# A change to a kernel

A Trainium2 kernel in raw Bass. Each change is traced through the code before it is run; then its result is given, and at the end why.

## The inputs

From the reference program:

~~~python
kernel_name = 'mk_adj_preln_d4_adj_r2_9f3f6d'
~~~

The reference program's inputs, by name, type and shape:

~~~text
x: float32 [8, 1024, 64]
adj: float32 [1024, 1024]
L0_gnn_H: float32 [1024, 64]
L0_gnn_W: float32 [64, 64]
L0_gnn_W_ind: float32 [64, 64]
L0_gnn_a_node: float32 [64]
L0_gnn_a_gn: float32 [64]
L0_gnn_a_ge: float32 [64]
L0_gnn_fcW: float32 [64, 128]
L0_gnn_fcb: float32 [128]
L0_gnn_av: float32 [128]
L1_gnn_W: float32 [64, 64]
L1_gnn_a: float32 [128]
L2_gnn_net_params: float32 [8192]
L3_gnn_Wh: float32 [8, 64, 128]
L3_gnn_bh: float32 [8, 128]
L3_gnn_W_out: float32 [1024, 64]
L3_gnn_b_out: float32 [64]
~~~

## The kernel

This version passes the check below. Parts that the changes do not touch are left out, as marked.

~~~python
from contextlib import ExitStack, contextmanager
import concourse.bass as bass
from concourse import mybir
ALU = mybir.AluOpType
ACT = mybir.ActivationFunctionType
F32 = mybir.dt.float32
F32R = mybir.dt.float32r
BF16 = mybir.dt.bfloat16
AX = mybir.AxisListType.X
P = 128
B, N, F = 8, 1024, 64
NT = N // P
HALF = N // 2
QUARTER = N // 4
HEADS, HID = 8, 128
# ... lines 16 to 20 left out
    def __init__(self, eng, sem, base=0):
        self.eng, self.sem, self.base, self.n = eng, sem, base, 0
# ... lines 23 to 28 left out
    before = nc.snapshot_sems()
# ... lines 30 to 34 left out
def layer_norm(nc, m, name, g):
    with ExitStack() as ctx:
# ... lines 37 to 50 left out
        loaded = nc.alloc_semaphore(name + "_loaded")
# ... lines 52 to 57 left out
        def _(sp):
            sp.wait_ge(cleared, len(g.clear))
            for place, src in g.loads:
                sp.dma_start(place, src).then_inc(loaded, 16)
            sp.wait_ge(loaded, 16 * len(g.loads))
        @block.vector
        def _(dve):
            link = Chain(dve, step)
            for q in range(parts):
                r = slice(q * rp, (q + 1) * rp)
                link(dve.tensor_reduce(mean[:, r], x[:, r, :], AX, ALU.add))
                link(dve.tensor_scalar(mean[:, r], mean[:, r], 1.0 / F, None, ALU.mult))
                dve.tensor_tensor(h[:, r, :], x[:, r, :],
                                  mean[:, r].unsqueeze(2).to_broadcast([P, rp, F]),
                                  ALU.subtract).then_inc(centred, 1)
            for q in range(parts):
                r = slice(q * rp, (q + 1) * rp)
                dve.wait_ge(squared, q + 1)
                ins = dve.tensor_reduce(var[:, r], sq[:, r, :], AX, ALU.add)
                link(ins)
            dve.tensor_scalar(var[:], var[:], 1.0 / F, EPS, ALU.mult, ALU.add).then_inc(var_ready, 1)
# ... lines 79 to 81 left out
            dve.scalar_tensor_tensor(out=h, in0=h, scalar=0.0,
                                     in1=var[:].unsqueeze(2).to_broadcast([P, rows, F]),
                                     op0=ALU.max, op1=ALU.mult)
        @block.scalar
        def _(act):
            for q in range(parts):
                r = slice(q * rp, (q + 1) * rp)
# ... lines 89 to 92 left out
def attention_pipeline(nc, m, ctx, name, vector_tiles):
    a = Mem()
    a.vector_tiles = vector_tiles
    def sb(n, shape, dt=F32):
        return ctx.enter_context(nc.sbuf_tensor(f"{name}_{n}", shape, dt))
    def sem(n):
        return nc.alloc_semaphore(f"{name}_{n}")
# ... lines 100 to 104 left out
    a.row_inv = sb("row_inv", [P, 2, NT])
    a.inv_cols = sb("inv_cols", [P, HALF])
    a.z = sb("z", [P, 2, HALF])
# ... lines 108 to 113 left out
    a.inv_ready = sem("inv_ready")
    a.inv_turned = sem("inv_turned")
    a.inv_copied = sem("inv_copied")
    a.z_ready = sem("z_ready")
    a.z_normed = sem("z_normed")
    return a
def pe_turn(pe, m, a, g, t, first):
    pe.wait_ge(a.exp_ready, g * NT + t + 1)
    for half in range(2):
        if not (first and t == 0):
            pe.wait_ge(a.copied[half], g * NT + t)
        for k in range(4):
            j = half * 4 + k
            ins = pe.transpose(m.ps_turn[:, half, k * P:(k + 1) * P],
                               a.weights[:, t % 3, j * P:(j + 1) * P], m.ident[:])
        ins.then_inc(a.turned[half], 1)
def pe_inverse_rows(pe, m, a, g, par):
    pe.wait_ge(a.inv_ready, g + 1)
    for t in range(NT):
        side, col = t // 2 % 2, t // 4 * QUARTER + t % 2 * P
        ins = pe.matmul(m.ps_misc[side * F:(side + 1) * F, 1, col:col + P],
                        a.row_inv[:, par, t:t + 1].to_broadcast([P, F]), m.ident[:],
                        start=True, stop=True)
    ins.then_inc(a.inv_turned, 1)
def pe_values(pe, m, a, g, half, js, values):
# ... lines 139 to 141 left out
    for j in js:
        for side in range(2):
            i = half * HALF + side * QUARTER
# ... lines 145 to 147 left out
    if half == 1 and js[-1] == NT - 1:
        ins.then_inc(a.z_ready, 1)
# ... lines 150 to 153 left out
def dve_mask(dve, m, a, g, par, t, scores, mask, first, alone=False):
# ... lines 155 to 159 left out
    dve.tensor_tensor_reduce(a.masked[:, t % 2, :], scores, mask, -1.0, HUGE, ALU.add, ALU.min,
# ... lines 161 to 167 left out
def dve_inverse(dve, m, a, g, par):
    dve.wait_ge(a.exp_ready, g * NT + NT)
    dve.reciprocal(a.row_inv[:, par, :], a.row_sum[:, par, :]).then_inc(a.inv_ready, 1)
def dve_normalise(dve, m, a, g, par):
    dve.wait_ge(a.z_ready, g + 1)
    dve.wait_ge(a.inv_copied, g + 1)
    dve.tensor_tensor(a.z[:, par, :], m.ps_misc[:, 0, :], a.inv_cols[:], ALU.mult)\
       .then_inc(a.z_normed, 1)
def act_exp(act, m, a, g, par, t, first):
# ... lines 177 to 179 left out
    act.activation(a.weights[:, t % 3, :], a.masked[:, t % 2, :], ACT.Exp, scale=-1.0,
# ... lines 181 to 193 left out
def split(nc, ctx, name, shape):
    return (ctx.enter_context(nc.sbuf_tensor(name + "_hi", shape, F32R)),
            ctx.enter_context(nc.sbuf_tensor(name + "_lo", shape, F32R)))
def empty_rows(nc, m):
    with ExitStack() as ctx:
# ... lines 199 to 212 left out
        def _(dve):
# ... lines 214 to 220 left out
            dve.tensor_scalar(sign[:], top[:], 0.0, -1.0, ALU.is_gt, ALU.mult).then_inc(found, 1)
            dve.wait_ge(found, 2)
            dve.wait_ge(counted, 1)
            dve.scalar_tensor_tensor(out=m.row_scale[:], in0=m.ps_score[:, 0, 0:NT * B]
                                     .rearrange("p (t b) -> p t b", b=B), scalar=0.0,
                                     in1=sign[:], op0=ALU.is_gt, op1=ALU.mult)
            dve.wait_ge(turned, 1)
            dve.tensor_scalar(m.marks[:], m.ps_score[:, 1, :], ZERO_COL, None, ALU.mult)
        @block.tensor
        def _(pe):
# ... lines 231 to 237 left out
            for t in range(NT):
                ins = pe.matmul(m.ps_score[:, 1, t * P:(t + 1) * P], zero[:, t, :], m.ident[:],
                                start=True, stop=True)
            ins.then_inc(turned, 1)
def last_attention(nc, m, w, d, x_saved):
    name = "hid"
    HEAD_UNITS = B * HEADS
    UNITS = HEAD_UNITS + B
    TILES = UNITS * NT
    Q = 32
    NB = N // Q
    RING = 4
    with ExitStack() as ctx:
        def sb(n, shape, dt=F32):
            return ctx.enter_context(nc.sbuf_tensor(f"{name}_{n}", shape, dt))
        def sem(n):
            return nc.alloc_semaphore(f"{name}_{n}")
# ... lines 255 to 263 left out
        row_inv = sb("row_inv", [P, 2, NT])
        inv_cols = sb("inv_cols", [P, P, NT])
        z = sb("z", [P, N])
        hidden = sb("hidden", [P, N])
        share = sb("share", [P, HALF])
        inv_rows = nc.dram_tensor("hid_inv_rows", (2, P, NT), F32).ap()
        row_space = nc.dram_tensor("hid_row_space", (2 * B, N, F), F32).ap()
        mark_rows = nc.dram_tensor("hid_mark_rows", (B, N), F32).ap()
        masks = sb("masks", [P, 2, N], BF16)
        x_in = wz[:].rearrange("p h d -> p (h d)").rearrange("p (k t f) -> p k t f", k=2, f=F)
        col_mask = sb("col_mask", [P, 2, N], BF16)
        col_flag = sb("col_flag", [P, B, NT], BF16)
# ... lines 276 to 283 stand in the diff
        gram_split = sem("gram_split")
        x_copied = sem("x_copied")
        rows_loaded = sem("rows_loaded")
        out_rows_loaded = sem("out_rows_loaded")
        weights_loaded = sem("weights_loaded")
        rows_saved = sem("rows_saved")
# ... lines 290 to 305 left out
        z_ready = sem("z_ready")
        z_normed = sem("z_normed")
        inv_ready = sem("inv_ready")
# ... lines 309 to 311 left out
        hidden_read = sem("hidden_read")
        hidden_done = sem("hidden_done")
        out_ready = sem("out_ready")
        out_taken = sem("out_taken")
        out_added = sem("out_added")
        rows_turned = sem("rows_turned")
        rows_back = sem("rows_back")
        flag_step = sem("flag_step")
        flags_ready = sem("flags_ready")
# ... lines 321 to 329 stand in the diff
        stored = sem("stored")
        def wide(lo):
            return m.ps_low[:, lo:lo + 2, :].rearrange("p a n -> p (a n)")
        def y_banks(g):
            return 0 if g == 0 else 2
        def prep_bank(n, k):
            return k if n == 0 else 1
        def batch_of(g):
            return g // HEADS if g < HEAD_UNITS else g - HEAD_UNITS
        def turn_back(p):
            if p % HEADS == 2 and HEADS < p < HEAD_UNITS + HEADS:
                return p // HEADS - 1
            return None
# ... lines 343 to 360 stand in the diff
                             allow_slow_non_contiguous=True).then_inc(col_stored, 16)
            def spread_flags(b):
                sp.wait_ge(col_stored, 16 * (b + 1))
                if b >= 2:
                    sp.wait_ge(mask_built, (b - 1) * NT)
                sp.dma_start(col_mask[:, b % 2, :],
                             col_rows[b].rearrange("(a n) -> a n", a=1).to_broadcast([P, N]))\
                    .then_inc(col_spread, 16)
            def load_x(b):
                if b >= 2:
                    sp.wait_ge(stored, 16 * (b - 1))
                else:
                    sp.wait_ge(hidden_ready, HEAD_UNITS)
                sp.dma_start(x_in[:, b % 2, :, :],
                             x_saved.rearrange("p (t b f) -> p t b f", b=B, f=F)[:, :, b, :])\
                    .then_inc(x_in_loaded, 16)
            def store(b):
                sp.wait_ge(final_ready, b + 1)
                sp.dma_start(d["out"][:, :, b, :], x_in[:, b % 2, :, :]).then_inc(stored, 16)
            def load_marks(b):
                sp.dma_start(m.marks[:], mark_rows[b].rearrange("(a n) -> a n", a=1).to_broadcast([P, N]))\
                  .then_inc(marks_loaded, 16)
            sp.dma_start(mark_rows, m.marks[0:B, :]).then_inc(marks_stored, 16)
            for place, src in w.loads:
                sp.dma_start(place, src).then_inc(weights_loaded, 16)
# ... lines 386 to 395 stand in the diff
                    if g:
                        sp.wait_ge(z_normed, g)
                    sp.dma_start(inv_cols[:].rearrange("p i t -> p (i t)"),
                                 inv_rows[g % 2].rearrange("(a p) t -> a (p t)", a=1).to_broadcast([P, N]))\
                        .then_inc(inv_spread, 16)
                if g % HEADS == HEADS - 3 and g // HEADS + 1 < B:
                    sp.wait_ge(y_split, g + 3)
                    load_marks(g // HEADS + 1)
# ... lines 404 to 420 stand in the diff
                if HEAD_UNITS <= g < UNITS:
                    load_x(g - HEAD_UNITS)
                if HEAD_UNITS - 3 <= g < UNITS - 3:
                    spread_flags(g - HEAD_UNITS + 3)
            sp.wait_ge(stored, 16 * B)
        @block.tensor
        def _(pe):
            def turn_rows(n, part, bank):
                for k in range(4):
                    t = 4 * part + k
                    for c in range(2):
                        ins = pe.matmul(m.ps_low[c * F:(c + 1) * F, bank, k * P:(k + 1) * P],
                                        m.h[:, t, n, :], m.ident[:], start=True, stop=True)
                return ins
            def rows_of_out(b):
                pe.wait_ge(out_added, (HEADS - 1) * (b + 1))
                for t in range(NT):
                    c, k = t // 2, t % 2
                    ins = pe.matmul(m.ps_low[k * F:(k + 1) * F, 1, c * P:(c + 1) * P], m.h[:, t, b, :],
                                    m.ident[:], start=True, stop=True)
                ins.then_inc(rows_turned, 1)
            def project(g):
                if g >= HEAD_UNITS:
                    pe.wait_ge(rows_back, g - HEAD_UNITS + 1)
# ... lines 445 to 448 left out
                for half in range(2):
                    for k in range(2):
                        ins = pe.matmul(m.ps_low[:, y_banks(g) + half, :], gram[k][:, g % HEADS, :],
                                        xs[:, g // HEADS % 2, half * HALF:(half + 1) * HALF],
                                        start=(k == 0), stop=(k == 1))
                ins.then_inc(y_ready, 1)
            def score(i):
# ... lines 456 to 462 left out
                for half in range(2):
                    for k in range(2):
                        ins = pe.matmul(m.ps_score[:, i % 2, half * HALF:(half + 1) * HALF],
                                        xs[:, batch_of(g) % 2, t * P:(t + 1) * P],
                                        y[g % 2][k][:, half * HALF:(half + 1) * HALF],
                                        start=(k == 0), stop=(k == 1))
                ins.then_inc(scores_ready, 1)
            def values(g, part):
                if part == 0:
                    if g >= HEAD_UNITS:
                        pe.wait_ge(out_rows_loaded, 16 * P // Q * (g - HEAD_UNITS + 1))
                    elif g % HEADS == 0:
                        pe.wait_ge(rows_loaded, 16 * P // Q * (g // HEADS + 1))
                    pe.wait_ge(tile_turned, (g + 1) * NT)
                    if g:
                        pe.wait_ge(hidden_read, g)
                    if g + 2 < UNITS:
                        pe.wait_ge(y_copied, g + 3)
                for b in range(part * NB // 4, (part + 1) * NB // 4):
                    c = b % 2
                    for a in range(P // Q):
                        ins = pe.matmul(m.ps_low[c * F:(c + 1) * F, a, 0:NT * Q],
                                        x_rep[a * Q:(a + 1) * Q, batch_of(g) % 2, b, :],
                                        weights_t[a * Q:(a + 1) * Q, g % 2, b, :, :],
# ... lines 487 to 489 left out
            def head_out(g):
                pe.wait_ge(z_normed, g + 1)
                if g:
                    pe.wait_ge(out_taken, g)
                for half in range(2):
                    ins = pe.matmul(m.ps_low[:, half, :], wz[:, g % HEADS, :],
# ... lines 496 to 509 stand in the diff
                pe.wait_ge(z_ready, g + 2)
                for half in range(2):
                    ins = pe.matmul(m.ps_low[half * F:(half + 1) * F, 0, :], wo[:, g % HEADS, :],
                                    hidden[:, half * HALF:(half + 1) * HALF],
                                    start=True, stop=True)
                ins.then_inc(out_ready, 1)
# ... lines 516 to 519 left out
            for h in range(HEADS):
# ... lines 521 to 523 left out
                pe.matmul(m.ps_low[:, h % 2, 0:P], w2, w2, start=True, stop=True).then_inc(gram_ready, 1)
# ... lines 525 to 529 left out
            for g in range(UNITS + 2):
                n, u = g // HEADS + 1, g % HEADS
                for t in range(NT):
                    if g * NT + t + 2 < TILES:
                        score(g * NT + t + 2)
                    if t == 0:
                        if n < B and u in (4, 5):
                            pe.wait_ge(x_split, 2 * n + u - 3)
                        if g and turn_back(g - 1) is not None:
                            pe.wait_ge(rows_back, turn_back(g - 1) + 1)
# ... lines 540 to 543 left out
                    if 2 <= t < 6 and 1 <= g <= UNITS:
                        values(g - 1, t - 2)
                    if t == 6 and n < B and u in (3, 4):
                        pe.wait_ge(z_ready, g)
                        turn_rows(n, u - 3, prep_bank(n, u - 3)).then_inc(x_turned, 1)
                    if t == 6 and turn_back(g) is not None:
                        pe.wait_ge(z_ready, g)
                        rows_of_out(turn_back(g))
                    if t == 6 and 2 <= g < HEAD_UNITS + 2:
                        project_out(g - 2)
                    if t == 7 and g + 2 < UNITS:
                        if g:
                            pe.wait_ge(z_ready, g)
# ... lines 557 to 560 left out
        def _(dve):
            def split_rows(n, part):
                dve.wait_ge(x_hi_ready, 2 * n + part + 1)
                cols = slice(part * HALF, (part + 1) * HALF)
                dve.tensor_tensor(xs[F:P, n % 2, cols], m.ps_low[F:P, prep_bank(n, part), :],
                                  xs[F:P, n % 2, cols], ALU.subtract).then_inc(x_split, 1)
            def find_largest(b):
                dve.wait_ge(rows_back, b + 1)
                dve.tensor_reduce(largest[:, b, :], m.h[:, :, b, :], AX, ALU.max, apply_absolute_value=True)\
                   .then_inc(flag_step, 1)
            def build_mask(i):
                b, t = i // NT - HEAD_UNITS, i % NT
                if t == 0:
                    dve.wait_ge(col_spread, 16 * (b + 1))
# ... lines 575 to 578 left out
            def mask_tile(i):
# ... lines 580 to 583 left out
                if g < HEAD_UNITS:
                    mask, scale = m.mask[:, t, :], m.row_scale[:, t, g // HEADS:g // HEADS + 1]
                else:
                    b = g - HEAD_UNITS
                    dve.wait_ge(mask_built, b * NT + t + 1)
                    mask, scale = masks[:, t % 2, :], row_flag[:, b, t:t + 1]
                dve.tensor_tensor_reduce(ring[:, i % RING, :], m.ps_score[:, i % 2, :], mask, scale, HUGE,
                                         ALU.add, ALU.min,
                                         neg_max[:, g % 2, t:t + 1]).then_inc(masked_ready, 1)
            def turn_tile(i):
                g, t = i // NT, i % NT
                dve.wait_ge(exp_ready, i + 1)
                if t == 0 and g >= 2:
                    dve.wait_ge(values_ready, g - 1)
                dve.transpose(weights_t[:, g % 2, :, t, :],
                              ring[:, i % RING, :].rearrange("p (b j) -> p b j", j=Q)).then_inc(tile_turned, 1)
            def leaky(g):
                dve.wait_ge(hidden_read, g + 1)
# ... lines 602 to 610 stand in the diff
                dve.wait_ge(gram_hi, h + 1)
                dve.tensor_tensor(gram[1][:, h, :], m.ps_low[:, h % 2, 0:P], gram[0][:, h, :],
                                  ALU.subtract).then_inc(gram_split, 1)
            dve.wait_ge(x_copied, 16)
            mask_tile(0)
            mask_tile(1)
            for g in range(UNITS + 2):
                n, u = g // HEADS + 1, g % HEADS
                for t in range(NT):
# ... lines 620 to 626 left out
                    if t == 1 and 1 <= g <= UNITS:
# ... lines 628 to 630 left out
                    if t == 1 and g and turn_back(g - 1) is not None:
                        find_largest(turn_back(g - 1))
# ... lines 633 to 635 left out
        def _(act):
            def round_rows(n, part):
                act.wait_ge(x_turned, 2 * n + part + 1)
                act.copy(xs[:, n % 2, part * HALF:(part + 1) * HALF],
                         m.ps_low[:, prep_bank(n, part), :]).then_inc(x_hi_ready, 1)
            def round_y(g):
# ... lines 642 to 645 left out
                if g >= HEAD_UNITS:
                    act.copy(xs[0:F, g % 2, :], m.ps_low[0:F, 2:4, :].rearrange("p a n -> p (a n)"))
# ... lines 648 to 654 left out
            def exp_tile(i):
                g, t = i // NT, i % NT
                act.wait_ge(masked_ready, i + 1)
                act.activation(ring[:, i % RING, :], ring[:, i % RING, :], ACT.Exp, scale=-1.0,
                               bias=neg_max[:, g % 2, t:t + 1],
                               accum_out=row_sum[:, g % 2, t:t + 1]).then_inc(exp_ready, 1)
            def copy_z(g):
# ... lines 662 to 664 left out
                act.copy(z[:].rearrange("p (t a j) -> p a t j", t=NT, a=P // Q),
                         m.ps_low[:, :, 0:NT * Q].rearrange("p a (t j) -> p a t j", j=Q)).then_inc(z_ready, 1)
            def activate(g):
# ... lines 668 to 670 left out
                act.activation(hidden[:], wide(0), ACT.Identity, bias=bias[:, g % HEADS:g % HEADS + 1])\
                   .then_inc(hidden_read, 1)
            def final_activate(g):
                b = g - HEAD_UNITS
                act.wait_ge(hidden_ready, g + 1)
                act.wait_ge(out_ready, HEAD_UNITS)
# ... lines 677 to 684 stand in the diff
                if adds > 0:
                    act.wait_ge(out_added, adds)
                if g % HEADS == 0:
                    act.copy(m.h[:, :, g // HEADS, :], m.ps_low[:, 0, :].rearrange("p (t f) -> p t f", f=F))\
                        .then_inc(out_taken, 1)
                else:
                    act.copy(share[:], m.ps_low[:, 0, :]).then_inc(out_taken, 1)
            def take_rows(b):
                act.wait_ge(rows_turned, b + 1)
                act.copy(m.h[:, :, b, :].rearrange("p (h c) f -> p h c f", h=2),
                         m.ps_low[:, 1, :].rearrange("p (c h f) -> p h c f", h=2, f=F)).then_inc(rows_back, 1)
            round_rows(0, 0)
            round_rows(0, 1)
            for h in range(HEADS):
                act.wait_ge(gram_ready, h + 1)
                act.copy(gram[0][:, h, :], m.ps_low[:, h % 2, 0:P]).then_inc(gram_hi, 1)
# ... lines 701 to 703 left out
            for g in range(UNITS + 2):
                n, u = g // HEADS + 1, g % HEADS
                for t in range(NT):
                    if g < UNITS:
                        exp_tile(g * NT + t)
                    if t == 0 and g + 1 < UNITS:
# ... lines 710 to 714 left out
                    if t == 3 and HEAD_UNITS <= g + 1 < UNITS:
                        copy_lo(g + 1)
                    if t == 6 and 1 <= g <= UNITS:
# ... lines 718 to 720 left out
                    if t == 6 and turn_back(g) is not None:
                        take_rows(turn_back(g))
                    if t == 6 and n < B and u in (3, 4):
                        round_rows(n, u - 3)
                    if t == 7 and g + 2 < UNITS:
                        round_y(g + 2)
        @block.gpsimd
        def _(pool):
            def split_y(g):
                pool.wait_ge(y_copied, g + 1)
                pool.wait_ge(y_hi, g + 1)
                if g >= HEAD_UNITS:
                    pool.tensor_tensor(y[g % 2][1][:], y_wide[:], y[g % 2][0][:], ALU.subtract)\
# ... lines 734 to 737 left out
                pool.tensor_tensor(y_wide[:], y_wide[:], y[g % 2][0][:], ALU.subtract).then_inc(y_lo, 1)
                pool.wait_ge(y_lo, g + 1)
                pool.tensor_tensor(y[g % 2][1][:], y_wide[:], m.marks[:], ALU.add).then_inc(y_split, 1)
            def normalise(g):
                pool.wait_ge(z_ready, g + 1)
                pool.wait_ge(inv_spread, 16 * (g + 1))
                rows = z[:].rearrange("p (t i) -> p t i", t=NT)
                pool.tensor_tensor(rows, rows, inv_cols[:].rearrange("p i t -> p t i"), ALU.mult)\
                    .then_inc(z_normed, 1)
            def add_out(g):
                if g % HEADS == 0:
                    return
                adds = g - g // HEADS - 1
                pool.wait_ge(out_taken, g + 1)
                if adds > 0:
                    pool.wait_ge(out_added, adds)
# ... lines 754 to 768 stand in the diff
                    .then_inc(flags_ready, 1)
                pool.tensor_scalar(row_flag[:, b, :], largest[:, b, :], 0.0, -1.0, ALU.is_gt, ALU.mult)\
                    .then_inc(flags_ready, 1)
            def add_x(g):
                b = g - HEAD_UNITS
                link = Chain(pool, final_step, b)
                pool.wait_ge(hidden_read, g + 1)
                pool.wait_ge(x_in_loaded, 16 * (b + 1))
# ... lines 777 to 794 stand in the diff
def project(nc, m, ctx, name, weight, width, dests):
    turned = ctx.enter_context(nc.sbuf_tensor(name + "_turned", [P, B // 2, N], F32))
    ready = nc.alloc_semaphore(name + "_ready")
    copied = nc.alloc_semaphore(name + "_copied")
    done = nc.alloc_semaphore(name + "_done")
    taken = [nc.alloc_semaphore(f"{name}_taken{i}") for i in range(2)]
    with ExitStack() as inner:
# ... lines 802 to 804 left out
        def _(pe):
            for q in range(B // 2):
                if q >= 2:
                    pe.wait_ge(copied, q - 1)
                for t in range(NT):
                    ins = pe.transpose(m.ps_score[:, q % 2, t * P:(t + 1) * P],
                                       m.h[:, t, 2 * q:2 * q + 2, :].rearrange("p a f -> p (a f)"),
                                       m.ident[:])
# ... lines 813 to 842 left out
def mix(nc, m, ctx, name, values, finish, act_finish=None):
# ... lines 844 to 848 left out
    with ExitStack() as inner:
# ... lines 850 to 869 left out
        def _(dve):
            for t in range(NT):
                dve.wait_ge(rounded, t + 1)
                dve.tensor_tensor(lo[:, t, :], values(t), hi[:, t, :], ALU.subtract).then_inc(parted, 1)
# ... lines 874 to 876 left out
class Weights:
    def __init__(self, nc, ctx, name):
        self.nc, self.ctx, self.name, self.clear, self.loads = nc, ctx, name, [], []
    def buffer(self, n, shape):
        return self.ctx.enter_context(self.nc.sbuf_tensor(f"{self.name}_{n}", shape, F32))
# ... lines 882 to 935 left out
def graph_layer(nc, m, g):
    with ExitStack() as ctx:
        for r in range(2):
            with ExitStack() as part:
# ... lines 940 to 942 left out
                def finish(dve, t, ps):
# ... lines 944 to 947 left out
                    return dve.scalar_tensor_tensor(out=x, in0=ps, scalar=0.0, in1=x,
                                                    op0=ALU.max, op1=ALU.add)
                mix(nc, m, part, f"gl{r}_m", lambda t: zw[:, t, :, :].rearrange("p b f -> p (b f)"), finish)
def graph_attention_layer(nc, m, g):
    name = "gat"
    with ExitStack() as ctx:
        def sb(n, shape, dt=F32):
            return ctx.enter_context(nc.sbuf_tensor(f"{name}_{n}", shape, dt))
        def sem(n):
            return nc.alloc_semaphore(f"{name}_{n}")
# ... lines 958 to 961 left out
        with ExitStack() as prep:
# ... lines 963 to 966 left out
            def _(pe):
                rows = w_rows[:].rearrange("o a f -> o (a f)")
                pe.matmul(m.ps_misc[:, 0, 0:P], rows, a_cols[:, 1:2].to_broadcast([F, P]),
# ... lines 970 to 973 left out
            def _(dve):
# ... lines 975 to 977 left out
                for k in range(2):
                    half = slice(k * F, (k + 1) * F)
# ... lines 980 to 987 left out
        z_exp = sb("z_exp", [P, HALF])
# ... lines 989 to 998 left out
        def _(pe):
# ... lines 1000 to 1014 left out
            for u in range(B):
# ... lines 1016 to 1028 left out
                if u:
                    pe.wait_ge(a.z_normed, u)
# ... lines 1031 to 1036 left out
        def _(act):
# ... lines 1038 to 1047 left out
            def exp_z(u):
                act.wait_ge(a.z_normed, u + 1)
# ... lines 1050 to 1072 left out
        def _(dve):
# ... lines 1074 to 1084 left out
            def add(u):
# ... lines 1086 to 1110 left out
def hypergraph_layer(nc, m, g):
    name = "hyp"
    EN = F
    with ExitStack() as ctx:
        def sb(n, shape, dt=F32):
            return ctx.enter_context(nc.sbuf_tensor(f"{name}_{n}", shape, dt))
# ... lines 1117 to 1120 left out
        ones = sb("ones", [P, P])
# ... lines 1122 to 1138 left out
        with ExitStack() as part:
            def psb(n, shape, dt=F32):
                return part.enter_context(nc.sbuf_tensor(f"{name}_{n}", shape, dt))
            def sem(n):
                return nc.alloc_semaphore(f"{name}_{n}")
# ... lines 1144 to 1156 left out
            def _(pe):
# ... lines 1158 to 1163 left out
                for half in range(2):
                    cols = slice(half * HALF, (half + 1) * HALF)
# ... lines 1166 to 1170 left out
                for half in range(2):
                    cols = slice(half * HALF, (half + 1) * HALF)
# ... lines 1173 to 1203 left out
        with ExitStack() as part:
# ... lines 1205 to 1208 left out
            def psb(n, shape, dt=F32):
                return part.enter_context(nc.sbuf_tensor(f"{name}_{n}", shape, dt))
            def sem(n):
                return nc.alloc_semaphore(f"{name}_{n}")
# ... lines 1213 to 1224 left out
            def _(pe):
                def spread_scores(b):
                    if b >= 2:
                        pe.wait_ge(copied, b - 1)
                    for half in range(2):
                        cols = slice(half * HALF, (half + 1) * HALF)
# ... lines 1231 to 1289 left out
            def _(dve):
# ... lines 1291 to 1300 left out
                def scale(b):
                    dve.wait_ge(summed, b + 1)
                    dve.tensor_scalar(edge_rows[:, b, :], m.ps_misc[:, b % 2, 0:F],
                                      row_sum[:, b:b + 1], None, ALU.mult).then_inc(scaled, 1)
# ... lines 1305 to 1321 left out
        with ExitStack() as part:
            def psb(n, shape, dt=F32):
                return part.enter_context(nc.sbuf_tensor(f"{name}_{n}", shape, dt))
            def sem(n):
                return nc.alloc_semaphore(f"{name}_{n}")
# ... lines 1327 to 1330 left out
            hidden = psb("hidden", [P, B, P])
# ... lines 1332 to 1387 left out
            def _(dve):
# ... lines 1389 to 1393 left out
                dve.tensor_copy(rows_t[:].rearrange("p (a b) e -> p a (b e)", a=2),
                                m.ps_score[0:F, :, 0:HALF]).then_inc(copied, 1)
                dve.tensor_copy(elus_t[:].rearrange("p (a b) e -> p a (b e)", a=2),
                                m.ps_score[0:F, :, HALF:N]).then_inc(copied, 1)
# ... lines 1398 to 1414 left out
        with ExitStack() as part:
            def psb(n, shape, dt=F32):
                return part.enter_context(nc.sbuf_tensor(f"{name}_{n}", shape, dt))
            def sem(n):
                return nc.alloc_semaphore(f"{name}_{n}")
# ... lines 1420 to 1424 left out
            share = psb("share", [P, 4, B * F])
# ... lines 1426 to 1449 left out
            def _(pe):
                with pe.Fori(0, slot_count(pe)) as k:
# ... lines 1452 to 1456 left out
                    def row_pair(t):
                        pe.wait_ge(rows_taken, k * NT + max(t + 1, 3))
                        row, away = row_banks(t)
                        cols = slice(t * P, (t + 1) * P)
# ... lines 1461 to 1476 left out
            def _(act):
                with act.Fori(0, slot_count(act)) as k:
                    act.wait_ge(beta_asked, k + 1)
                    act.activation(beta[:], beta[:], ACT.Exp, scale=-1.0).then_inc(beta_exped, 1)
# ... lines 1481 to 1506 left out
            def _(dve):
# ... lines 1508 to 1515 left out
                with dve.Fori(0, slot_count(dve)) as k:
                    link = Chain(dve, step, 2 + k * steps)
                    dve.wait_ge(small_ready, k + 1)
                    dve.tensor_tensor(beta[:], small[:, :, B:2 * B], gate[:], ALU.add).then_inc(beta_asked, 1)
                    dve.wait_ge(coef_taken, k + 1)
                    link(dve.tensor_tensor(coef[:], small[:, :, 0:B], best[:], ALU.subtract))
                    dve.scalar_tensor_tensor(out=coef[:], in0=coef[:], scalar=0.0,
                                             in1=linked[:].unsqueeze(2).to_broadcast([P, NT, B]),
                                             op0=ALU.min, op1=ALU.mult).then_inc(coef_asked, 1)
# ... lines 1525 to 1527 left out
                    def scale_away(t):
# ... lines 1529 to 1531 left out
                        dve.tensor_tensor(by_batch(diff[:, t % 2, :]), by_batch(row_banks(t)[1]),
                                          along(beta, t), ALU.mult).then_inc(diff_ready, 1)
# ... lines 1534 to 1567 left out
def mix_pair(nc, m, name, neighbours, coef_sum, fc_w, fc_b, av):
    with ExitStack() as ctx:
        def sb(n, shape, dt=F32):
            return ctx.enter_context(nc.sbuf_tensor(f"{name}_{n}", shape, dt))
        def sem(n):
            return nc.alloc_semaphore(f"{name}_{n}")
# ... lines 1574 to 1584 left out
        def _(pe):
# ... lines 1586 to 1606 left out
            for b in range(B):
                q = b // 2
                for s in range(2):
# ... lines 1610 to 1613 left out
                    for half in range(2):
                        cols = slice(half * HALF, (half + 1) * HALF)
# ... lines 1616 to 1625 left out
        def _(act):
# ... lines 1627 to 1634 left out
            act.activation(first[:], first[:], ACT.Exp, scale=-1.0).then_inc(exped, 1)
        @block.vector
        def _(dve):
# ... lines 1638 to 1652 left out
            for b in range(B):
# ... lines 1654 to 1659 left out
                dve.tensor_tensor(apart[:, b % 2, :], tanhs[:, b % 2, 0, :], tanhs[:, b % 2, 1, :],
                                  ALU.subtract).then_inc(parted, 1)
# ... lines 1662 to 1674 left out
def load(nc, m, d):
    with ExitStack() as ctx:
# ... lines 1677 to 1680 left out
        def _(sp):
            for t in range(0, NT, 4):
                sp.dma_start(m.x[:, t:t + 4], d["x"][:, t:t + 4]).then_inc(x_loaded, 16)
            sp.wait_ge(x_loaded, 16 * (NT // 4))
        @block.gpsimd
        def _(pool):
            pool.memset(m.ident[:], 0.0).then_inc(zeroed, 1)
# ... lines 1688 to 1690 left out
def prepare_graph(nc, m, adj):
    with ExitStack() as ctx:
# ... lines 1693 to 1712 left out
        def _(dve):
            for t in range(NT):
                dve.tensor_scalar(m.mask[:, t, :], adj[:, t, :], 0.0, NEG, ALU.is_le, ALU.mult)
            dve.tensor_reduce(m.deg_inv[:], adj[:], AX, ALU.add).then_inc(summed, 1)
# ... lines 1717 to 1720 left out
def four_layers(nc, d, stages=None):
    with ExitStack() as ctx:
        m = Mem()
        def sb(n, shape, dt=F32):
            return ctx.enter_context(nc.sbuf_tensor(n, shape, dt))
# ... lines 1726 to 1729 left out
        m.ident = sb("ident", [P, P])
# ... lines 1731 to 1733 left out
        m.ps_low = ctx.enter_context(nc.psum_tensor("ps_low", [P, 4, HALF], F32))
# ... lines 1735 to 1798 left out
~~~

## The check

Each version is built for the chip and then run in the instruction-level simulator with its race detector on. The run must end, and the outputs must be finite and agree with the reference within bounds. A version can fail by a data race, a semaphore race, a deadlock, NaN or inf, wrong values, a read of memory that it has not written, or a refusal by the build. The simulator fills memory that was never written with NaN and refuses most reads of bytes that still belong to an earlier tile.

## Change 1, to the kernel above

~~~diff
--- before.py
+++ after.py
@@ -276,8 +276,10 @@
         row_flag = sb("row_flag", [P, B, NT])
         largest = sb("largest", [P, B, NT])
         fold = sb("fold", [P, F])
-        ones = sb("ones", [P, P], F32R)
-        out_bias = sb("out_bias", [P, F], F32R)
+        out_bias = sb("out_bias", [P, F])
+        shifted = sb("shifted", [P, NT, F])
+        inv_high = sb("inv_high", [P, 2, NT])
+        inv_low = sb("inv_low", [P, 2, NT])
         col_rows = nc.dram_tensor("hid_col_rows", (B, N), BF16).ap()
         gram_ready = sem("gram_ready")
         gram_hi = sem("gram_hi")
@@ -321,9 +323,11 @@
         col_stored = sem("col_stored")
         col_spread = sem("col_spread")
         mask_built = sem("mask_built")
-        bias_cleared = sem("bias_cleared")
         bias_loaded = sem("bias_loaded")
-        bias_ready = sem("bias_ready")
+        rows_shifted = sem("rows_shifted")
+        shifted_saved = sem("shifted_saved")
+        inv_step = sem("inv_step")
+        scales_ready = sem("scales_ready")
         x_in_loaded = sem("x_in_loaded")
         final_step = sem("final_step")
         final_ready = sem("final_ready")
@@ -343,18 +347,22 @@
         block = ctx.enter_context(nc.Block())
         @block.sync
         def _(sp):
-            def load_rows(k, loaded):
-                sp.dma_start(row_space[k].rearrange("(t p) f -> p t f", p=P), m.h[:, :, k % B, :])\
+            def load_rows(n):
+                sp.dma_start(row_space[n].rearrange("(t p) f -> p t f", p=P), m.h[:, :, n, :])\
                   .then_inc(rows_saved, 16)
-                sp.wait_ge(rows_saved, 16 * (k + 1))
+                sp.wait_ge(rows_saved, 16 * (n + 1))
+                replicate(n, rows_loaded)
+            def replicate(k, loaded):
                 for a in range(P // Q):
                     sp.dma_start(x_rep[a * Q:(a + 1) * Q, k % 2, :, :],
                                  row_space[k].rearrange("(b c) f -> c b f", c=Q)).then_inc(loaded, 16)
+            def save_shifted(b):
+                sp.wait_ge(rows_shifted, b + 1)
+                sp.dma_start(row_space[B + b].rearrange("(t p) f -> p t f", p=P), shifted[:])\
+                  .then_inc(shifted_saved, 16)
             def load_bias():
-                sp.wait_ge(bias_cleared, 1)
-                for k in range(2):
-                    sp.dma_start(share[k * Q:k * Q + 1, 0:F],
-                                 d["L3_gnn_b_out"].rearrange("(a f) -> a f", a=1)).then_inc(bias_loaded, 16)
+                sp.dma_start(out_bias[:], d["L3_gnn_b_out"].rearrange("(a f) -> a f", a=1).to_broadcast([P, F]))\
+                  .then_inc(bias_loaded, 16)
             def store_flags(b):
                 sp.wait_ge(flags_ready, 2 * b + 2)
                 sp.dma_start(col_rows[b].rearrange("(t p) -> p t", p=P), col_flag[:, b, :],
@@ -386,10 +394,10 @@
             sp.dma_start(x_saved, m.x[:].rearrange("p t b f -> p (t b f)")).then_inc(x_copied, 16)
             sp.wait_ge(marks_stored, 16)
             load_marks(0)
-            load_rows(0, rows_loaded)
+            load_rows(0)
             load_bias()
             for g in range(UNITS + 2):
-                if g < UNITS:
+                if g < HEAD_UNITS:
                     sp.wait_ge(inv_ready, g + 1)
                     sp.dma_start(inv_rows[g % 2], row_inv[:, g % 2, :]).then_inc(inv_stored, 16)
                     sp.wait_ge(inv_stored, 16 * (g + 1))
@@ -404,17 +412,18 @@
                 if g % HEADS == 1 and g // HEADS + 1 < B:
                     if g >= HEADS:
                         sp.wait_ge(values_ready, g - 1)
-                    load_rows(g // HEADS + 1, rows_loaded)
+                    load_rows(g // HEADS + 1)
                 if g == HEAD_UNITS - 4:
-                    sp.wait_ge(rows_back, 1)
+                    sp.wait_ge(shifted_saved, 16)
                     sp.wait_ge(values_ready, HEAD_UNITS - HEADS)
-                    load_rows(B, out_rows_loaded)
+                    replicate(B, out_rows_loaded)
                 if HEAD_UNITS <= g < UNITS - 1:
                     b = g - HEAD_UNITS + 1
-                    sp.wait_ge(rows_back, b + 1)
+                    sp.wait_ge(shifted_saved, 16 * (b + 1))
                     sp.wait_ge(values_ready, g)
-                    load_rows(B + b, out_rows_loaded)
+                    replicate(B + b, out_rows_loaded)
                 if g and turn_back(g - 1) is not None:
+                    save_shifted(turn_back(g - 1))
                     store_flags(turn_back(g - 1))
                 if g >= HEAD_UNITS + 2:
                     store(g - HEAD_UNITS - 2)
@@ -496,14 +505,11 @@
                                     z[:, half * HALF:(half + 1) * HALF], start=True, stop=True)
                 ins.then_inc(hidden_ready, 1)
             def final_rows(g):
-                pe.wait_ge(bias_ready, 2)
-                pe.wait_ge(z_normed, g + 1)
+                pe.wait_ge(z_ready, g + 1)
                 pe.wait_ge(out_taken, HEAD_UNITS)
-                pe.matmul(m.ps_low[:, 0, :], ones[:],
-                          out_bias[:].unsqueeze(1).to_broadcast([P, NT, F]), start=True, stop=False)
                 for t in range(NT):
                     ins = pe.matmul(m.ps_low[:, 0, t * F:(t + 1) * F], z[:, t * P:(t + 1) * P], fold[:],
-                                    start=False, stop=(t == NT - 1))
+                                    start=True, stop=True)
                 ins.then_inc(hidden_ready, 1)
             def project_out(g):
                 pe.wait_ge(hidden_done, g + 1)
@@ -602,9 +608,17 @@
                 dve.scalar_tensor_tensor(out=hidden[:], in0=hidden[:], scalar=0.01, in1=hidden[:],
                                          op0=ALU.mult, op1=ALU.max).then_inc(hidden_done, 1)
             def invert(g):
-                if g >= 2:
+                if g >= HEAD_UNITS + 2:
+                    dve.wait_ge(hidden_read, g - 1)
+                elif g >= 2:
                     dve.wait_ge(inv_stored, 16 * (g - 1))
                 dve.reciprocal(row_inv[:, g % 2, :], row_sum[:, g % 2, :]).then_inc(inv_ready, 1)
+                if g >= HEAD_UNITS:
+                    dve.wait_ge(inv_ready, g + 1)
+                    dve.tensor_scalar(inv_high[:, g % 2, :], row_inv[:, g % 2, :], 0.99, None, ALU.mult)\
+                       .then_inc(scales_ready, 1)
+                    dve.tensor_scalar(inv_low[:, g % 2, :], row_inv[:, g % 2, :], 0.01, None, ALU.mult)\
+                       .then_inc(scales_ready, 1)
             split_rows(0, 0)
             split_rows(0, 1)
             for h in range(HEADS):
@@ -677,8 +691,14 @@
                 act.wait_ge(out_added, (HEADS - 1) * B)
                 if b:
                     act.wait_ge(final_ready, b)
-                act.activation(hidden[:, 0:HALF], m.ps_low[:, 0, :], ACT.Relu, scale=0.99)
-                act.activation(share[:], m.ps_low[:, 0, :], ACT.Identity, scale=0.01).then_inc(hidden_read, 1)
+                act.wait_ge(scales_ready, 2 * b + 2)
+                for t in range(NT):
+                    cols = slice(t * F, (t + 1) * F)
+                    act.activation(hidden[:, cols], m.ps_low[:, 0, cols], ACT.Relu,
+                                   scale=inv_high[:, g % 2, t:t + 1])
+                    ins = act.activation(share[:, cols], m.ps_low[:, 0, cols], ACT.Identity,
+                                         scale=inv_low[:, g % 2, t:t + 1])
+                ins.then_inc(hidden_read, 1)
             def take_out(g):
                 act.wait_ge(out_ready, g + 1)
                 adds = g - (g + HEADS - 1) // HEADS
@@ -754,15 +774,14 @@
                 out = m.h[:, :, g // HEADS, :]
                 pool.tensor_tensor(out, out, share[:].rearrange("p (t f) -> p t f", f=F), ALU.add)\
                     .then_inc(out_added, 1)
-            def spread_bias():
-                pool.tensor_scalar(ones[:], m.ident[:], 0.0, 1.0, ALU.mult, ALU.add)
-                pool.tensor_tensor(fold[:], m.ident[:, 0:F], m.ident[:, F:P], ALU.add)
-                pool.wait_ge(bias_loaded, 32)
-                pool.tensor_copy(out_bias[:], share[:, 0:F]).then_inc(bias_ready, 1)
-                pool.wait_ge(bias_ready, 1)
-                pool.tensor_tensor(out_bias[Q:2 * Q, :], share[Q:2 * Q, 0:F], out_bias[Q:2 * Q, :], ALU.subtract)\
-                    .then_inc(bias_ready, 1)
-                pool.wait_ge(bias_ready, 2)
+            def shift_rows(b):
+                if b == 0:
+                    pool.wait_ge(bias_loaded, 16)
+                else:
+                    pool.wait_ge(shifted_saved, 16 * b)
+                pool.wait_ge(rows_back, b + 1)
+                pool.tensor_tensor(shifted[:], m.h[:, :, b, :], out_bias[:].unsqueeze(1).to_broadcast([P, NT, F]),
+                                   ALU.add).then_inc(rows_shifted, 1)
             def find_empty(b):
                 pool.wait_ge(flag_step, b + 1)
                 pool.tensor_scalar(col_flag[:, b, :], largest[:, b, :], 0.0, NEG, ALU.is_equal, ALU.mult)\
@@ -777,18 +796,17 @@
                 x = x_in[:, b % 2, :, :].rearrange("p t f -> p (t f)")
                 link(pool.tensor_tensor(x, x, share[:], ALU.add))
                 pool.tensor_tensor(x, x, hidden[:, 0:HALF], ALU.add).then_inc(final_ready, 1)
-            pool.memset(share[:, 0:F], 0.0).then_inc(bias_cleared, 1)
+            pool.tensor_tensor(fold[:], m.ident[:, 0:F], m.ident[:, F:P], ALU.add)
             split_y(0)
             for g in range(UNITS + 2):
                 if g + 1 < UNITS:
                     split_y(g + 1)
-                if g == 1:
-                    spread_bias()
                 if g >= HEAD_UNITS + 2:
                     add_x(g - 2)
                 if g and turn_back(g - 1) is not None:
+                    shift_rows(turn_back(g - 1))
                     find_empty(turn_back(g - 1))
-                if 1 <= g <= UNITS:
+                if 1 <= g <= HEAD_UNITS:
                     normalise(g - 1)
                 if 2 <= g < HEAD_UNITS + 2:
                     add_out(g - 2)
~~~

### Trace

1. Hunks in order.
- Buffers: `ones` goes, `out_bias` becomes F32, and `shifted` [P,8,64], `inv_high` and `inv_low` [P,2,8] are new.
- Semaphores: `bias_cleared` and `bias_ready` go. `rows_shifted`, `shifted_saved`, `inv_step` and `scales_ready` arrive.
- SP helpers: `load_rows` is split into save and `replicate`, `save_shifted` is new, and `load_bias` broadcasts into `out_bias`.
- SP loop: inverse rows only for `g < HEAD_UNITS`; `replicate` waits on `shifted_saved`.
- PE `final_rows`: waits on `z_ready`, has no bias matmul, and uses eight single matmuls into `ps_low` bank 0.
- DVE `invert`: a new wait branch and two scaled copies for g >= 64.
- ACT `final_activate`: sixteen 64-column activations with per-partition scales.
- Pool: `spread_bias` goes, `shift_rows` is new, `fold` moves to the front, and `normalise` stops at unit 63.

2. Space. `shifted` is 2048 B, the two scale buffers 64 B each, and `ones` frees 512 B, so growth is 1664 B per partition. The total cannot be formed, since lines 255 to 263 and the setup are left out. Two semaphores net are added, and `inv_step` is unused. Nothing printed points to exhaustion.

3. Is the arithmetic the same? Softmax weights divided by `row_sum` add to 1, so the weighted mean of `h + b` equals the weighted mean of `h`, plus `b`. Dropping `normalise` leaves z unscaled. The final scale is `inv * 0.99` under Relu and `inv * 0.01` under Identity, with `inv` positive, so their sum is the leaky value of the normalised row.

Does the scale meet the right row? `copy_z` lays z out as (t, a, j), so column t*128 + a*32 + j is row a*32+j of tile t. `z[:, t * P:(t + 1) * P]` as stationary operand puts that row on the same output partition. `row_sum[:, g % 2, t:t + 1]` was accumulated on that partition for tile t. The indices agree.

4. `m.h[:, :, b, :]` when it is shifted: is it node-major? `take_out` first leaves features on partitions. `rows_of_out` transposes them, and `take_rows` writes `(p, h c, f)`, with node tile h*4+c. `shift_rows` waits `rows_back, b + 1`, which that copy increments. So `shifted` has node-major rows, and the save pattern `(t p) f -> p t f` matches. The printed unshifted reader `find_largest` still reads `m.h`, which is not altered.

5. Bias load. `out_bias` is written only by the DMA in `load_bias`, whose source repeats one 64-element row to 128 partitions, like `load_marks`. Pool waits `bias_loaded, 16` at b = 0, its first read, and later reads follow on the same queue. Dtypes are F32 on both sides, so no casting DMA is visible. The Pool add has SBUF operands only and is legal.

6. Trips of `shifted`. `turn_back(p)` is not None at p = 10, 18, ..., 66, giving b = 0..7, so Pool and SP act at g = 11, 19, ..., 67. At b = 0 Pool increments `rows_shifted` to 1 and SP saves to `row_space[8]`. At b = 1 Pool waits `shifted_saved, 16`, so the buffer is not overwritten during the save. At b = 7 it waits 112, met by the save at g = 59. Only one save is ever in flight, so the partial-increment hazard that the Trainium skill describes for DMAs sharing a semaphore (DMA page) does not arise.

7. `replicate`. At g = 60 SP waits `shifted_saved` 16, issued at g = 11, and `values_ready` 56. x_rep slot 0 was last read by batch 6, units 48 to 55, so it is free. At g = 64, b = 1 needs 32 and `values_ready` 64, which frees slot 1 after batch 7. At g = 70, b = 7 needs 128, issued at g = 67. SP therefore never waits for a save that comes later in its own program. `load_rows` still counts `rows_saved` 16 to 128 in order.

8. Could `save_shifted` stall SP against Pool? At g = 11 SP needs Pool's `shift_rows(0)`, which needs `rows_back` 1 from PE and ACT iteration 10 plus the bias. `rows_of_out(0)` needs `out_added` 7, completed by `add_out(7)` in Pool iteration 9. At g = 67 Pool runs `add_x(65)` before `shift_rows(7)`, needing `x_in_loaded` 32, issued at SP g = 65, and `hidden_read` 66 from PE/ACT iteration 67. The next statement, `store_flags`, already depends on `find_empty` directly behind `shift_rows`. No new cycle appears.

9. Inverse path for heads. SP issues `inv_stored` for g = 0..63. Pool's normalise runs over units 0..63 and waits up to 16*64 on `inv_spread`, which matches. Printed waits on `z_normed` are in SP's head branch and `head_out`, both heads only. The opening lines of `copy_z` are left out, so no claim rests on them.

10. `invert`, first changed trips. Unit 64 takes the `elif` and waits 16*63; unit 65 waits 16*64. Both are reachable and protect `row_inv` from the stores of units 62 and 63. Unit 66 waits `hidden_read` 65, meaning `final_activate(64)` has read slot 0 of the scale buffers. That ACT work waited `scales_ready` 2, so the older DVE reads of `row_inv` are done too. The last, unit 71, waits 70.

Same-engine RAW: DVE's drain does not make that safe, as the Trainium skill warns (VectorE page). `dve.wait_ge(inv_ready, g + 1)` stands between the reciprocal and its two readers, so this closes.

11. `scales_ready` reaches 2b+2 after both copies of batch b, all increments coming from DVE in order. Can it deadlock? The printed range `1 <= g <= UNITS` with its body left out leaves the exact call unseen, but inverse work for g-1 is needed for heads in that pattern. Unit 66's wait needs only unit 64's activation, two units earlier.

12. `final_rows`. z is complete at `z_ready, g + 1`, and bank 0 was read by the same `copy_z`. Eight matmuls with `start=True` share one bank: each clears written-bits but not data, and none accumulates, so disjoint columns survive. K is 128, so `fold` adds both halves. Is `fold` written for PE? It is Pool's first instruction, before every `split_y`. Each core runs its shares in order, and a later completion joins all eight. PE also waits on head units' `z_normed`, incremented by later Pool work, before final units. Ordered.

13. `final_activate` writes `hidden` and `share` in 64-column pieces covering 512. Earlier readers are covered by `out_ready`, `out_added` and `final_ready, b`. The one `hidden_read` increment is on the last of sixteen activations; ScalarE is strict FIFO. A [P,1] F32 scale pointer is legal, with PSUM input. The next `values` waits `hidden_read`, keeping PE off bank 0 during these reads. `share` no longer needs clearing, because the bias is no longer staged in it and ACT writes it whole.

14. Weighing: no printed fault. The riskiest access is reuse of the scale buffers, closed by `dve.wait_ge(hidden_read, g - 1)`; next is `shifted`, closed by `pool.wait_ge(shifted_saved, 16 * b)`. What is left is unseen space and unseen waits. The forecast is a pass.

Verdict before the run: it passes the check (chance of passing: 86 in 100).

### Result

The version failed with a semaphore race.

~~~text
SemaphoreRace: DVE (I-23066) waits for semaphore $140 hid_col_spread >= 48, which can be met by SP (I-6185) (incremented it to 48) and also by SP (I-6196) (incremented it to 64): on hardware the wait may pass after either.
~~~

## Trying a fix

DVE's 48 is `build_mask` for b = 2. SP's step to 48 is `spread_flags(2)` at g = 63; its step to 64 is `spread_flags(3)` at g = 64. `mask_built` 16 covers batch 1 only, so that step follows neither the wait nor the landing of the third spread. The old inverse store and its `inv_stored` wait stood between them; `if g < HEAD_UNITS:` removed both. From g = 66 the wait on `stored` follows a later DMA and does the same duty. Without it lie also `spread_flags(4)`, `load_x(1)` against the wait for 16, and the replications at g = 65 and 66 on `out_rows_loaded`. One cure is for SP to see each earlier load complete before issuing its successor. Waiting on each load's own semaphore supplies that without restoring inverse traffic.

~~~diff
--- before.py
+++ after.py
@@ -372,4 +372,5 @@
                 if b >= 2:
                     sp.wait_ge(mask_built, (b - 1) * NT)
+                    sp.wait_ge(col_spread, 16 * b)
                 sp.dma_start(col_mask[:, b % 2, :],
                              col_rows[b].rearrange("(a n) -> a n", a=1).to_broadcast([P, N]))\
@@ -380,4 +381,6 @@
                 else:
                     sp.wait_ge(hidden_ready, HEAD_UNITS)
+                if b:
+                    sp.wait_ge(x_in_loaded, 16 * b)
                 sp.dma_start(x_in[:, b % 2, :, :],
                              x_saved.rearrange("p (t b f) -> p t b f", b=B, f=F)[:, :, b, :])\
@@ -422,4 +425,5 @@
                     sp.wait_ge(shifted_saved, 16 * (b + 1))
                     sp.wait_ge(values_ready, g)
+                    sp.wait_ge(out_rows_loaded, 16 * P // Q * b)
                     replicate(B + b, out_rows_loaded)
                 if g and turn_back(g - 1) is not None:
~~~

Each new wait asks for exactly the total already issued on its semaphore: 16b for spreads and x loads, 64b for replications. The next increment is therefore ordered after all those the consumer counted. Those DMAs need nothing further from SP, so no cycle arises, and no space is added. What remains is a second fault in left-out lines, most likely in how `copy_z` protects `z` now that final units skip `normalise`. Chance of passing: 83 in 100.

The patched version passed the check.

The run confirms that waiting for the previous load closes the reported race. No run tested the `x_in_loaded` and `out_rows_loaded` hunks alone, and the patched version was not run on a chip. It cures the fault and keeps the change, giving up overlap between successive loads on one semaphore; some waits, such as the one before `spread_flags(2)`, repeat order already there. The forecast's doubt about `copy_z` guessed at left-out lines.

## Why change 1 failed

By the Trainium skill's DMA page, a semaphore increment lands after every earlier write of its engine. So the full count of a later SP transfer that runs on all sixteen engines, as the store to `inv_rows` does with its 128 partitions, also proves the spread complete. Beside `inv_stored`, the earlier kernel had such a count in `rows_saved`, awaited inside `load_rows(B + b, out_rows_loaded)`.

The same page reports stale data on trn2 when in-flight DMAs share a semaphore, so a chip could read an incomplete mask; not run there.

The trace in hindsight. Step 6 stated the right hazard, DMAs sharing a semaphore, but applied it only to `shifted_saved`. Step 9 counted `inv_stored` and `inv_spread` and never asked what else the removed waits ordered. No step visited `spread_flags`, whose lines are unchanged.

Listing every SP wait at g = 64 would have shown the gap: `shifted_saved` 32 is met by a save issued at g = 19, `col_stored` 64 by a store issued at g = 35, and `values_ready` 64, `hidden_ready` 64 and `mask_built` 16 count engine work. None follows a DMA issued after the spread of g = 63.

Step 7 closed `replicate` on slot reuse and deadlock only. At g = 65 `replicate(B + 2)` waits `values_ready` 65, which covers the load counted to 64, not the one counted to 128. Step 8 looked at `x_in_loaded` only for deadlock, and only at 32, which needs both loads in full. The exposed wait is the one for 16 in `add_x(64)`: at g = 65 `load_x(1)` is issued after neither that wait nor the landing of `load_x(0)`. Step 14's claim of no printed fault was therefore false; the patched version adds the missing waits.

To carry over. When a change drops a wait, with or without the DMA it belonged to, list the DMAs that the waiting engine issues on a shared counting semaphore. For each consumer's wait, check that the next increment, the one it does not count, is still ordered after that wait or after all the increments that it counts.
